# A change to a kernel

A Trainium2 kernel in raw Bass. Each change is traced through the code before it is run; then its result is given, and at the end why.

## The inputs

From the reference program:

~~~python
kernel_name = 'mk_decoder_preln_d1_seqx_r4_3ad1a2'
~~~

The reference program's inputs, by name, type and shape:

~~~text
x: float32 [4, 1024, 256]
ctx_1024: float32 [4, 77, 256]
mask_BxSxS2_ik1: int32 [4, 1024, 77]
L0_attn_Wq: float32 [256, 256]
L0_attn_bq: float32 [256]
L0_attn_Wk: float32 [256, 64]
L0_attn_bk: float32 [64]
L0_attn_Wv: float32 [256, 64]
L0_attn_bv: float32 [64]
L0_attn_Wo: float32 [256, 256]
L0_attn_bo: float32 [256]
L0_xattn_Wq: float32 [16, 256, 64]
L0_xattn_Wk: float32 [16, 256, 64]
L0_xattn_Wv: float32 [16, 256, 64]
L0_xattn_Wo: float32 [1024, 256]
L0_ffn_ln_scale: float32 [256]
L0_ffn_ln_bias: float32 [256]
L0_ffn_gate_w: float32 [8, 256]
L0_ffn_Wg: float32 [8, 256, 512]
L0_ffn_Wu: float32 [8, 256, 512]
L0_ffn_Wd: float32 [8, 512, 256]
L0_ffn_sWg: float32 [256, 512]
L0_ffn_sWu: float32 [256, 512]
L0_ffn_sWd: float32 [512, 256]
~~~

## The kernel

This version passes the check below. Parts that the changes do not touch are left out, as marked.

~~~python
import concourse.bass as bass
from concourse import mybir
from contextlib import ExitStack
F32 = mybir.dt.float32
BF16 = mybir.dt.bfloat16
I32 = mybir.dt.int32
U32 = mybir.dt.uint32
ALU = mybir.AluOpType
ACT = mybir.ActivationFunctionType
AX = mybir.AxisListType
P = 128
D = 256
KD = D // P
B = 4
S = 1024
TB = S // P
NT = B * TB
LN_EPS = 1e-5
QUAD = 4
NH = 16
NKV = 4
GH = NH // NKV
HD = D // NH
NG = B * NKV
SCALE = HD ** -0.5
NE = 8
TOP = 2
# ... lines 28 to 30 left out
VW = 32
# ... lines 32 to 34 left out
HALF = 512
# ... lines 36 to 38 left out
NU = GH * TB
def at(i, per, plus):
    return i * per + plus
def peeled(i, below):
    return isinstance(i, int) and i < below
def staggered(eng, n, lags, step):
    depth = max(lags) + 1
    low = depth + 1 + (depth + 1) % 2
    for s in range(low):
        step(lambda lag, s=s: (s - lag, (s - lag) % 2) if 0 <= s - lag < n else None)
    if low < n:
        with eng.Fori(low // 2, n // 2) as j:
            for e in range(2):
                step(lambda lag, j=j, e=e: (j * 2 + (e - lag), (e - lag) % 2))
    for s in range(n, n + depth - 1):
        step(lambda lag, s=s: (s - lag, (s - lag) % 2) if 0 <= s - lag < n else None)
# ... lines 55 to 65 left out
    X, ident, VA, q_parts, k_parts = T["X"], T["ident"], T["VA"], T["q_parts"], T["k_parts"]
    with ExitStack() as ctx:
        def sb(name, shape, dt=F32):
            return ctx.enter_context(nc.sbuf_tensor(name, shape, dt))
        def sem(name):
            return ctx.enter_context(nc.semaphore(name))
# ... lines 72 to 76 left out
        stats = sb("stats", [P, 2, QUAD, 6])
        mean_var = sb("mean_var", [P, 2, QUAD, 2])
        var_eps = sb("var_eps", [P, 2, QUAD])
        neg_half = sb("neg_half", [P, QUAD])
        rstd = sb("rstd", [P, 2, QUAD])
# ... lines 82 to 85 left out
        psT = ctx.enter_context(nc.psum_tensor("psT", [P, 2, HALF], F32))
        psQ = ctx.enter_context(nc.psum_tensor("psQ", [P, 3, HALF], F32))
        psV = ctx.enter_context(nc.psum_tensor("psV", [P, 2, HALF], F32))
        NQ = NT // QUAD
# ... lines 90 to 93 left out
        stats_done = sem("stats_done")
        mv_done = sem("mv_done")
        veps_done = sem("veps_done")
        rstd_done = sem("rstd_done")
# ... lines 98 to 111 left out
        block = ctx.enter_context(nc.Block())
# ... lines 113 to 195 left out
                        dve.sem_inc(T["waited_dve"], 1)
                    dve.wait_ge(stats_done, at(i, QUAD, QUAD))
                    dve.sem_inc(T["waited_dve"], 1)
# ... lines 199 to 295 left out
        def sb(name, shape, dt=F32):
            return ctx.enter_context(nc.sbuf_tensor(name, shape, dt))
        def sem(name):
            return ctx.enter_context(nc.semaphore(name))
# ... lines 300 to 302 left out
        neg_max = sb("neg_max", [P, NU])
# ... lines 304 to 315 left out
        neg_done = sem("neg_done")
# ... lines 317 to 324 left out
        exp_done = sem("exp_done")
# ... lines 326 to 329 left out
        block = ctx.enter_context(nc.Block())
# ... lines 331 to 422 left out
            def exps(i):
                for c in range(TB):
                    for h in range(GH):
                        u = c * GH + h
                        act.wait_ge(b_done, count(i, NU, u + 1))
                        if c >= 2 or not (isinstance(i, int) and i < 1):
                            if h == 0:
                                act.wait_ge(pv_done, count(i, TB, c - 1))
                        act.activation(PT[:, c % 2, h, :], psB[:, u % 2, :, :].rearrange("p a n -> p (a n)"), ACT.Exp,
                                       scale=SCALE).then_inc(exp_done, 1)
                    if c == 0 and not (isinstance(i, int) and i < 1):
                        take_out(count(i, 1, -1))
# ... lines 435 to 504 left out
XH = 16
XD = 64
SC = 77
XW = XH * XD
NPR = XH // 2
NPK = -(-XH * SC // P)
SBANKS = [(0, 6), (6, 6), (12, 4)]
XSCALE = XD ** -0.5
NEG = -1e10
NEG_RAW = NEG / XSCALE
def phase_self_out(nc, T):
    X, OU, ident = T["X"], T["OU"], T["ident"]
    with ExitStack() as ctx:
        def sb(name, shape, dt=F32):
            return ctx.enter_context(nc.sbuf_tensor(name, shape, dt))
        def sem(name):
            return ctx.enter_context(nc.semaphore(name))
        wo = sb("wo_sb", [P, KD, D])
        bo = sb("bo_sb", [P, D])
        OT = sb("OT", [P, 2, NKV, P])
        recip = sb("recip", [P, 2, NH])
        ON = sb("ON", [P, 2, D])
        ONT = sb("ONT", [P, 2, KD, P])
        psR = ctx.enter_context(nc.psum_tensor("psR", [P, 2, HALF], F32))
        psU = ctx.enter_context(nc.psum_tensor("psU", [P, 2, HALF], F32))
        psY = ctx.enter_context(nc.psum_tensor("psY", [P, 2, HALF], F32))
        w_in = sem("so_w_in")
# ... lines 532 to 534 left out
        recip_done = sem("so_recip_done")
# ... lines 536 to 540 left out
        block = ctx.enter_context(nc.Block())
# ... lines 542 to 557 left out
        def _(pool):
            pool.wait_ge(w_in, 32)
            with pool.Fori(0, NT) as i:
                pool.tensor_tensor(X[:, i, :], X[:, i, :], bo[:, :], ALU.add).then_inc(bias_added, 1)
                pool.wait_ge(bias_added, at(i, 1, 1))
# ... lines 563 to 592 left out
        def _(dve):
            def step(tile):
                if t := tile(0):
                    i, e = t
                    rows = psR[:, e, :].rearrange("p (h r) -> p h r", r=VW)
# ... lines 598 to 613 left out
        def _(act):
            def copy(i, e):
                act.wait_ge(turned, at(i, 1, 1))
                if not peeled(i, 2):
                    act.wait_ge(y_done, at(i, 1, -1))
                act.activation(ONT[:, e, :, :], psU[:, e, 0:D].rearrange("p (k n) -> p k n", k=KD), ACT.Copy).then_inc(turned_in, 1)
            copy(0, 0)
            copy(1, 1)
            with act.Fori(1, NT // 2) as j:
                copy(j * 2, 0)
                copy(j * 2 + 1, 1)
def phase_context(nc, T):
    ident, MX, VO = T["ident"], T["MX"], T["VO"]
    with ExitStack() as ctx:
        def sb(name, shape, dt=F32):
            return ctx.enter_context(nc.sbuf_tensor(name, shape, dt))
        def sem(name):
            return ctx.enter_context(nc.semaphore(name))
        wk = sb("wkx_sb", [P, KD, XW])
        wv = sb("wvx_sb", [P, KD, XW])
        wqT = sb("wqxT_sb", [P, NPR, D])
        wo = sb("wox_sb", [P, NPR, D])
# ... lines 636 to 642 stand in the diff
        psM = ctx.enter_context(nc.psum_tensor("psMc", [P, 3, HALF], F32))
        wk_in, wv_in, wq_in, wo_in = (sem(f"cx_w{n}_in") for n in "kvqo")
        cleared = sem("cx_cleared")
# ... lines 646 to 650 left out
        prod_done = sem("cx_prod_done")
        prod_in = [sem("cx_prod_in_act"), sem("cx_prod_in_dve")]
        block = ctx.enter_context(nc.Block())
        NMX = KD * len(SBANKS)
        NPROD = NMX + NPK // 2
        def product_out(b, v):
            u = NPROD * b + v
            if v < NMX:
                k, n = divmod(v, len(SBANKS))
                first, heads = SBANKS[n]
# ... lines 661 to 664 left out
        def _(sp):
            for b in range(B):
                if b >= 2:
                    sp.wait_ge(turned, b - 1)
                sp.dma_start(cx[:, b % 2, :], T["ctx"][b, :, :]).then_inc(c_in[b % 2], 16)
                if b == 0:
                    sp.dma_start(wk[:, :, :], T["Wkx"].rearrange("(k p) n -> p k n", p=P)).then_inc(wk_in, 16)
                    sp.dma_start(wv[:, :, :], T["Wvx"].rearrange("(k p) n -> p k n", p=P)).then_inc(wv_in, 16)
                    sp.dma_start(wqT[:, :, :], T["WqxT"].rearrange("(k p) n -> p k n", p=P)).then_inc(wq_in, 16)
# ... lines 674 to 680 stand in the diff
                pe.wait_ge(c_in[b % 2], 16 * (b // 2 + 1))
                if b:
                    pe.wait_ge(turned_in, b)
                for k in range(KD):
                    mm = pe.transpose(psT[:, 0, k * SC:(k + 1) * SC], cx[:, b % 2, k * P:(k + 1) * P], ident[0:SC, 0:SC])
                mm.then_inc(turned, 1)
                pe.wait_ge(turned_in, b + 1)
                for w, w_in, psum, done, read in ((wk, wk_in, psK, k_done, k_in), (wv, wv_in, psV, v_done, v_in)):
                    if b == 0:
                        pe.wait_ge(w_in, 16)
# ... lines 691 to 698 left out
            def products(b):
                for v in range(NPROD):
# ... lines 701 to 709 left out
                    if v < NMX:
                        k, n = divmod(v, len(SBANKS))
                        first, heads = SBANKS[n]
                        for r in range(heads // 2):
                            mm = pe.matmul(psM[:, u % 3, r * 2 * SC:(r + 1) * 2 * SC], wqT[:, first // 2 + r, k * P:(k + 1) * P],
                                           KX[:, b % 2, first // 2 + r, :], start=True, stop=True)
                    else:
                        for half in range(2):
                            c = 2 * (v - NMX) + half
# ... lines 719 to 725 stand in the diff
            for b in range(B):
                if b + 1 < B:
                    prepare(b + 1)
                products(b)
        @block.vector
        def _(dve):
# ... lines 732 to 742 stand in the diff
                    u = NPROD * b + v
                    if u % 2 == 1:
                        to, source = product_out(b, v)
                        dve.wait_ge(prod_done, u + 1)
# ... lines 747 to 756 stand in the diff
            def prepare(b):
                act.wait_ge(turned, b + 1)
                if b:
                    act.wait_ge(v_done, 2 * b)
                act.activation(cxT[:, :, :], psT[:, 0, 0:KD * SC].rearrange("p (k n) -> p k n", n=SC), ACT.Copy).then_inc(turned_in, 1)
                for q in range(2):
                    act.wait_ge(k_done, 2 * b + q + 1)
                    if b >= 2:
                        act.wait_ge(prod_done, NPROD * (b - 2) + NMX)
                    for half in range(2):
                        rows = slice(half * XD, (half + 1) * XD)
                        act.activation(KX[rows, b % 2, 4 * q:4 * q + 4, half * SC:(half + 1) * SC],
                                       psK[rows, q, 0:4 * SC].rearrange("p (r n) -> p r n", n=SC), ACT.Copy).then_inc(k_in, 1)
            def take_in(b):
                for v in range(NPROD):
                    u = NPROD * b + v
                    if u % 2 == 0:
                        to, source = product_out(b, v)
                        act.wait_ge(prod_done, u + 1)
                        act.activation(to, source, ACT.Copy).then_inc(prod_in[0], 1)
            act.wait_ge(cleared, 2)
            prepare(0)
            for b in range(B):
                if b + 1 < B:
# ... lines 781 to 787 stand in the diff
        def sem(name):
            return ctx.enter_context(nc.semaphore(name))
        mask = sb("mask_sb", [P, 2, SC], I32)
        stats = sb("x_stats", [P, 2, 6])
        mean_var = sb("x_mean_var", [P, 2, 2])
        var_eps = sb("x_var_eps", [P, 2])
        neg_half = sb("x_neg_half", [P, 1])
# ... lines 795 to 813 stand in the diff
        veps_done = sem("x_veps_done")
        rstd_done = sem("x_rstd_done")
        xn_done = sem("x_xn_done")
# ... lines 817 to 823 stand in the diff
        scaled = sem("x_scaled")
# ... lines 825 to 836 stand in the diff
                    sp.wait_ge(s_in, at(i, 3, -3))
                sp.dma_start(mask[:, e, :], mk[i, :, :]).then_inc(mask_in[e], 16)
            load(0, 0)
            load(1, 1)
            with sp.Fori(1, NT // 2) as j:
                load(j * 2, 0)
                load(j * 2 + 1, 1)
            for e in range(2):
                sp.wait_ge(mask_in[e], 16 * (NT // 2))
        @block.gpsimd
# ... lines 847 to 868 stand in the diff
                def scores(banks):
                    if t := tile(L_S):
                        i, e = t
                        pe.wait_ge(xt_in, at(i, 1, 1))
                        for n in banks:
                            first, heads = SBANKS[n]
                            if not peeled(i, 1):
                                pe.wait_ge(s_in, at(i, 3, n - 2))
                            for k in range(KD):
                                mm = pe.matmul(psS[:, n, 0:heads * SC], xnT[:, e, k, :], MX[:, i // TB, k, first * SC:(first + heads) * SC],
                                               start=(k == 0), stop=(k == KD - 1))
                            mm.then_inc(s_done, 1)
                scores([0, 1])
                if t := tile(L_E):
                    i, e = t
                    pe.wait_ge(scaled, at(i, 1, 1))
                    for n, (first, tiles) in enumerate(EBANKS):
# ... lines 886 to 892 stand in the diff
                    i, e = t
                    if not peeled(i, 1):
                        pe.wait_ge(xt_in, at(i, 1, 0))
                    pe.wait_ge(xn_done, at(i, 1, 1))
# ... lines 897 to 902 stand in the diff
                        pe.wait_ge(y_in, at(i, 1, 0))
                    for c in range(NPK):
                        if c % 4 == 0:
# ... lines 906 to 928 stand in the diff
                    dve.wait_ge(stats_done, at(i, 1, 1))
                    dve.sem_inc(T["waited_dve"], 1)
                    dve.bn_aggr(mean_var[:, e, :], stats[:, e, :]).then_inc(mv_done, 1)
                    dve.wait_ge(mv_done, at(i, 1, 1))
                    dve.tensor_scalar(var_eps[:, e:e + 1], mean_var[:, e, 1:2], LN_EPS, None, ALU.add).then_inc(veps_done, 1)
                if t := tile(L_S):
                    i, e = t
                    dve.wait_ge(filled, at(i, 1, 1))
                    dve.wait_ge(mask_in[e], at(i - e, 8, 16))
# ... lines 938 to 955 stand in the diff
                    if not peeled(i, 2):
# ... lines 957 to 966 stand in the diff
                        act.wait_ge(e_done, at(i, 3, n + 1))
                        if n == 0 and not peeled(i, 1):
# ... lines 969 to 1131 stand in the diff
    return ([sem("x_even"), sem("x_odd")],) + tuple(sem(name) for name in (
        "t_done", "t_in", "g_done", "u_done", "silu_done", "h_done", "ht_done", "ht_in", "y_done", "y_in"))
def shared_half(nc, T, first, base, pool_beside, dve_beside=None, sync_beside=None):
    X, XF, ident = T["X"], T["XF"], T["ident"]
    N = NT // 2
    tag = f"s{first}"
    with ExitStack() as ctx:
        def sb(name, shape, dt=F32):
            return ctx.enter_context(nc.sbuf_tensor(f"{tag}_{name}", shape, dt))
        def psum(name, banks):
            return ctx.enter_context(nc.psum_tensor(f"{tag}_{name}", [P, banks, HALF], F32))
        def sem(name):
            return ctx.enter_context(nc.semaphore(f"{tag}_{name}"))
# ... lines 1145 to 1152 left out
        psG, psU, psT, psH, psY = psum("psG", 2), psum("psU", 2), psum("psT", 1), psum("psH", 1), psum("psY", 2)
        w_in = sem("w_in")
        x_in, t_done, t_in, g_done, u_done, silu_done, h_done, ht_done, ht_in, y_done, y_in = T["tile_sems"]
        block = ctx.enter_context(nc.Block())
# ... lines 1157 to 1180 left out
        def _(pool):
            pool_beside(pool)
# ... lines 1183 to 1261 left out
def phase_scatter(nc, T):
    XF, POS, xs = T["XF"], T["POS"], T["xs"]
    with nc.semaphore("scattered") as scattered:
# ... lines 1265 to 1271 left out
def phase_route(nc, T):
    LG, W12, POS, tile_expert = T["LG"], T["W12"], T["POS"], T["tile_expert"]
    with ExitStack() as ctx:
        def sb(name, shape, dt=F32):
            return ctx.enter_context(nc.sbuf_tensor(name, shape, dt))
        def sem(name):
            return ctx.enter_context(nc.semaphore(name))
# ... lines 1279 to 1288 left out
        both = sb("r_both", A3)
        den = sb("r_den", [P, NT])
        before = sb("r_before", [P, P])
# ... lines 1292 to 1302 left out
        const = sem("r_const")
        step_done = sem("r_step_done")
        max_off = sem("r_max_off")
        exp_done = sem("r_exp_done")
        chosen_done = sem("r_chosen_done")
        counted = sem("r_counted")
        slots_done = sem("r_slots_done")
        block = ctx.enter_context(nc.Block())
        def over_e(ap):
# ... lines 1312 to 1317 stand in the diff
            pool.wait_ge(const, 1)
            pool.affine_select(out=before[:, :], in_=ones[:, :], compare_op=ALU.is_gt, fill=0.0,
                               base=0, pattern=[[1, P]], channel_multiplier=-1).then_inc(const, 1)
            pool.wait_ge(const, 2)
            pool.iota(order[:, :], [[-1, NE]], base=NE, channel_multiplier=0,
                      allow_small_or_imprecise_dtypes=True).then_inc(const, 1)
            pool.wait_ge(const, 3)
            pool.iota(tile_no[:, :], [[1, NTM]], base=0, channel_multiplier=0,
                      allow_small_or_imprecise_dtypes=True).then_inc(const, 1)
        @block.scalar
        def _(act):
            act.wait_ge(max_off, 1)
            act.activation(ex[:, :, :], ex[:, :, :], ACT.Exp).then_inc(exp_done, 1)
        @block.tensor
        def _(pe):
            pe.wait_ge(const, 2)
            pe.wait_ge(chosen_done, 1)
            flat = both[:, :, :].rearrange("p t e -> p (t e)")
            pe.matmul(ps[:, 0, :, :].rearrange("p t e -> p (t e)"), before[:, :], flat, start=True, stop=True)
            pe.matmul(ps[:, 1, :, :].rearrange("p t e -> p (t e)"), ones[:, :], flat, start=True, stop=True).then_inc(counted, 1)
# ... lines 1338 to 1395 left out
def phase_experts(nc, T):
    base = NT // 2
    ident, WG, WU, WD, tile_expert, xs, ys = (T[k] for k in ("ident", "WG", "WU", "WD", "tile_expert", "xs", "ys"))
    with ExitStack() as ctx:
        def sb(name, shape, dt=F32):
            return ctx.enter_context(nc.sbuf_tensor(name, shape, dt))
        def sem(name):
            return ctx.enter_context(nc.semaphore(name))
# ... lines 1404 to 1409 left out
        psG = ctx.enter_context(nc.psum_tensor("m_psG", [P, 2, HALF], F32))
        psU = ctx.enter_context(nc.psum_tensor("m_psU", [P, 2, HALF], F32))
        psT = ctx.enter_context(nc.psum_tensor("m_psT", [P, 1, HALF], F32))
        psH = ctx.enter_context(nc.psum_tensor("m_psH", [P, 1, HALF], F32))
        psY = ctx.enter_context(nc.psum_tensor("m_psY", [P, 2, HALF], F32))
        x_in, t_done, t_in, g_done, u_done, silu_done, h_done, ht_done, ht_in, y_done, y_in = T["tile_sems"]
        y_out = [sem("m_y_out_even"), sem("m_y_out_odd")]
        block = ctx.enter_context(nc.Block())
# ... lines 1418 to 1420 left out
        def _(sp):
            def load(i, e):
                if not peeled(i, 2):
                    sp.wait_ge(t_done, at(i, 1, base - 1))
                sp.dma_start(xt[:, e, :], xs_t[i, :, :]).then_inc(x_in[e], 16)
            load(0, 0)
            load(1, 1)
            with sp.Fori(1, NTM // 2) as j:
                load(j * 2, 0)
                load(j * 2 + 1, 1)
            for e in range(2):
                sp.wait_ge(x_in[e], 8 * (base + NTM))
        @block.gpsimd
        def _(pool):
            def store(i, e):
                pool.wait_ge(y_in, at(i, 1, base + 1))
                pool.dma_start(ys_t[i, :, :], yt[:, e, :]).then_inc(y_out[e], 16)
            with pool.Fori(0, NTM // 2) as j:
                store(j * 2, 0)
                store(j * 2 + 1, 1)
            for e in range(2):
                pool.wait_ge(y_out[e], 16 * (NTM // 2))
# ... lines 1443 to 1523 left out
def phase_combine(nc, T):
    X, W12, POS, ys, out = T["X"], T["W12"], T["POS"], T["ys"], T["out"]
    with ExitStack() as ctx:
        def sem(name):
            return ctx.enter_context(nc.semaphore(name))
        NB = 4
        rows = ctx.enter_context(nc.sbuf_tensor("c_rows", [P, TOP, NB, D], F32))
        gathered = [sem(f"c_gathered{n}") for n in range(NB)]
        first = sem("c_first")
# ... lines 1533 to 1543 left out
        def add(dve, i, e):
# ... lines 1545 to 1559 left out
def decoder_layer(nc, T):
    with ExitStack() as ctx:
        def dram(name, shape, dt):
            return nc.dram_tensor(name, shape, dt, kind="Internal").ap()
        def sb(stack, name, shape, dt=F32):
            T[name] = stack.enter_context(nc.sbuf_tensor(name, shape, dt))
# ... lines 1566 to 1570 left out
        T["waited_dve"] = ctx.enter_context(nc.semaphore("waited_dve"))
        T["waited_pool"] = ctx.enter_context(nc.semaphore("waited_pool"))
        sb(ctx, "X", [P, NT, D])
        sb(ctx, "ident", [P, P])
        with ExitStack() as attention:
            sb(attention, "VA", [P, NG, TB, VW])
            sb(attention, "OU", [P, NKV, B * S])
            with ExitStack() as stacks:
                sb(stacks, "QS", [P, SLOTS, GH, S], BF16)
                sb(stacks, "KS", [P, SLOTS, S], BF16)
                T["loaded"] = [stacks.enter_context(nc.semaphore(f"loaded_{e}")) for e in ("even", "odd")]
# ... lines 1582 to 1594 stand in the diff
        sb(ctx, "WG", [P, NE, KD, FI])
        sb(ctx, "WU", [P, NE, KD, FI])
# ... lines 1597 to 1603 stand in the diff
        phase_combine(nc, T)
def kernel(**inputs):
    import numpy as np
    import concourse.bacc as bacc
    from concourse.bass_utils import run_bass_kernel_spmd
    def rows(name):
# ... lines 1610 to 1617 left out
    wo = np.asarray(inputs["L0_attn_Wo"]).reshape(GH, NKV, HD, D).transpose(1, 0, 2, 3)
# ... lines 1619 to 1633 left out
    T = {name: nc.dram_tensor(f"in_{name}", a.shape, mybir.dt.from_np(a.dtype), kind="ExternalInput").ap()
         for name, a in arrays.items()}
# ... lines 1636 to 1639 left out
~~~

## The check

Each version is built for the chip and then run in the instruction-level simulator with its race detector on. The run must end, and the outputs must be finite and agree with the reference within bounds. A version can fail by a data race, a semaphore race, a deadlock, NaN or inf, wrong values, a read of memory that it has not written, or a refusal by the build. The simulator fills memory that was never written with NaN and refuses most reads of bytes that still belong to an earlier tile. The race detector takes semaphore waits and drains, with what follows from them, as order. Queue order serves between TensorE's matmuls and transposes, except in the row-tile case below; on another engine it does not order a compute instruction's write after an earlier compute instruction's read, whatever the distance. It also counts as data races, when nothing orders them, two engines on one PSUM bank and 32-partition quadrant, reads included; two matmuls from different row tiles of one tiling mode into one bank and quadrant; and two Pool instructions in which different Q7 cores both read or both write the same 16 partitions, the cores being counted from each operand's start partition. A wait on an engine's compute instruction covers its earlier compute instructions. Most reads of SBUF or PSUM bytes last written under another tensor's name are refused, padding included.

## Change 1, to the kernel above

~~~diff
--- before.py
+++ after.py
@@ -636,7 +636,7 @@
         cx = sb("cx", [SC, 2, D])
         cxT = sb("cxT", [P, KD, SC])
         KX = sb("cx_keys", [P, 2, NPR, 2 * SC])
-        VZ = sb("cx_values", [P, 2, NPR, P + 2 * SC + P])
+        VZ = sb("cx_values", [P, NPR, P + 2 * SC + P])
         psT = ctx.enter_context(nc.psum_tensor("psTc", [P, 1, HALF], F32))
         psK = ctx.enter_context(nc.psum_tensor("psKc", [P, 2, HALF], F32))
         psV = ctx.enter_context(nc.psum_tensor("psVc", [P, 2, HALF], F32))
@@ -674,7 +674,7 @@
                     sp.dma_start(wo[:, :, :], T["Wox"].rearrange("(k p) n -> p k n", p=P)).then_inc(wo_in, 16)
         @block.gpsimd
         def _(pool):
-            pool.memset(VZ[:, :, :, :], 0.0).then_inc(cleared, 1)
+            pool.memset(VZ[:, :, :], 0.0).then_inc(cleared, 1)
         @block.tensor
         def _(pe):
             def prepare(b):
@@ -719,7 +719,7 @@
                             pairs = [r for r in range(NPR) if 2 * SC * r < P * (c + 1) and 2 * SC * (r + 1) > P * c]
                             for r in pairs:
                                 window = P * c - 2 * SC * r + P
-                                mm = pe.matmul(psM[:, u % 3, half * D:(half + 1) * D], VZ[:, b % 2, r, window:window + P], wo[:, r, :],
+                                mm = pe.matmul(psM[:, u % 3, half * D:(half + 1) * D], VZ[:, r, window:window + P], wo[:, r, :],
                                                start=(r == pairs[0]), stop=(r == pairs[-1]))
                     mm.then_inc(prod_done, 1)
             prepare(0)
@@ -732,11 +732,11 @@
             def prepare(b):
                 for q in range(2):
                     dve.wait_ge(v_done, 2 * b + q + 1)
-                    if b >= 2:
-                        dve.wait_ge(prod_done, NPROD * (b - 1))
+                    if b:
+                        dve.wait_ge(prod_done, NPROD * b)
                     for half in range(2):
                         rows = slice(half * XD, (half + 1) * XD)
-                        dve.tensor_copy(VZ[rows, b % 2, 4 * q:4 * q + 4, P + half * SC:P + (half + 1) * SC],
+                        dve.tensor_copy(VZ[rows, 4 * q:4 * q + 4, P + half * SC:P + (half + 1) * SC],
                                         psV[rows, q, 0:4 * SC].rearrange("p (r n) -> p r n", n=SC)).then_inc(v_in, 1)
             def take_in(b):
                 for v in range(NPROD):
@@ -747,10 +747,8 @@
                         dve.tensor_copy(to, source).then_inc(prod_in[1], 1)
             dve.memset(KX[:, :, :, :], 0.0).then_inc(cleared, 1)
             dve.wait_ge(cleared, 2)
-            prepare(0)
             for b in range(B):
-                if b + 1 < B:
-                    prepare(b + 1)
+                prepare(b)
                 take_in(b)
         @block.scalar
         def _(act):
@@ -781,7 +779,7 @@
                     prepare(b + 1)
                 take_in(b)
 def phase_cross(nc, T):
-    X, ident, MX, VO = T["X"], T["ident"], T["MX"], T["VO"]
+    X, XF, LG, ident, MX, VO = T["X"], T["XF"], T["LG"], T["ident"], T["MX"], T["VO"]
     with ExitStack() as ctx:
         def sb(name, shape, dt=F32):
             return ctx.enter_context(nc.sbuf_tensor(name, shape, dt))
@@ -795,19 +793,38 @@
         rstd = sb("x_rstd", [P, 2])
         xn = sb("x_xn", [P, 2, D])
         xnT = sb("x_xnT", [P, 2, KD, P])
-        SX = sb("x_scores", [P, 2, NPK * P])
-        row_max = sb("x_row_max", [P, XH])
-        row_sum = sb("x_row_sum", [P, XH])
+        SX = sb("x_scores", [P, 2, XH * SC])
+        PX = sb("x_probs", [P, 2, NPK * P])
+        row_max = sb("x_row_max", [P, 2, XH])
+        neg_max = sb("x_neg_max", [P, 2, XH])
+        row_sum = sb("x_row_sum", [P, 2, XH])
         recip = sb("x_recip", [P, XH])
         ET = sb("x_ET", [P, NPK, P])
+        gate = sb("gate_sb", [P, KD, NE])
+        affine = sb("affine_sb", [P, 2, KD])
+        n_stats = sb("n_stats", [P, 2, 2, 6])
+        n_mean_var = sb("n_mean_var", [P, 2, 2, 2])
+        n_var_eps = sb("n_var_eps", [P, 2, 2])
+        n_rstd = sb("n_rstd", [P, 2, 2])
+        xr = sb("n_xr", [P, 2, D])
+        xrT = sb("n_xrT", [P, 2, KD, P])
         psS = ctx.enter_context(nc.psum_tensor("psS", [P, 3, HALF], F32))
         psE = ctx.enter_context(nc.psum_tensor("psE", [P, 3, HALF], F32))
         psX = ctx.enter_context(nc.psum_tensor("psX", [P, 1, HALF], F32))
         psY = ctx.enter_context(nc.psum_tensor("psYx", [P, 1, HALF], F32))
-        L_LN, L_XT, L_S, L_SM, L_E, L_Y = 0, 1, 2, 3, 4, 5
+        L_LN, L_XT, L_S, L_SM, L_E, L_Y, L_XF, L_XR, L_RT, L_LM, L_LG = LAGS = range(11)
+        RX, LX = slice(D, 2 * D), slice(D, D + NE)
         EBANKS = [(0, 4), (4, 4), (8, NPK - 8)]
         mask_in = [sem("x_mask_in_even"), sem("x_mask_in_odd")]
         const = sem("x_const")
+        w_in = sem("n_w_in")
+        n_stats_done = [sem("n_stats1"), sem("n_stats2")]
+        n_mv_done = [sem("n_mv1"), sem("n_mv2")]
+        n_veps_done = [sem("n_veps1"), sem("n_veps2")]
+        n_rstd_done = [sem("n_rstd1"), sem("n_rstd2")]
+        xf_done, xr_done = sem("n_xf_done"), sem("n_xr_done")
+        rt_done, rt_in = sem("n_rt_done"), sem("n_rt_in")
+        l_done, l_in = sem("n_l_done"), sem("n_l_in")
         filled = sem("x_filled")
         stats_done = sem("x_stats_done")
         mv_done = sem("x_mv_done")
@@ -817,7 +834,7 @@
         xt_done, xt_in = sem("x_xt_done"), sem("x_xt_in")
         s_done, s_in = sem("x_s_done"), sem("x_s_in")
         max_done = sem("x_max_done")
-        sub_done = sem("x_sub_done")
+        neg_done = sem("x_neg_done")
         exp_done = sem("x_exp_done")
         sum_done = sem("x_sum_done")
         recip_done = sem("x_recip_done")
@@ -825,12 +842,14 @@
         e_done, e_in = sem("x_e_done"), sem("x_e_in")
         y_done, y_in = sem("x_y_done"), sem("x_y_in")
         block = ctx.enter_context(nc.Block())
-        def by_head(e):
-            return SX[:, e, 0:XH * SC].rearrange("p (h n) -> p h n", n=SC)
+        def by_head(A, e):
+            return A[:, e, 0:XH * SC].rearrange("p (h n) -> p h n", n=SC)
         def over_keys(ap):
             return ap.rearrange("p (h a) -> p h a", a=1).to_broadcast([P, XH, SC])
         @block.sync
         def _(sp):
+            sp.dma_start(gate[:, :, :], T["gateT"].rearrange("(k p) n -> p k n", p=P)).then_inc(w_in, 16)
+            sp.dma_start(affine[:, :, :], T["affine"]).then_inc(w_in, 16)
             mk = T["mask"].rearrange("b (t p) n -> (b t) p n", p=P)
             def load(i, e):
                 if not peeled(i, 2):
@@ -847,22 +866,28 @@
         def _(pool):
             pool.memset(neg_half[:, :], -0.5).then_inc(const, 1)
             pool.wait_ge(const, 1)
-            pool.memset(SX[:, :, XH * SC:NPK * P], 0.0).then_inc(const, 1)
+            pool.memset(PX[:, :, XH * SC:NPK * P], 0.0).then_inc(const, 1)
             pool.wait_ge(const, 2)
             def step(tile):
                 if t := tile(L_S):
                     i, e = t
                     if not peeled(i, 2):
-                        pool.wait_ge(e_done, at(i, 3, -3))
+                        pool.wait_ge(exp_done, at(i, XH, -XH))
                         pool.sem_inc(T["waited_pool"], 1)
-                    pool.memset(SX[:, e, 0:XH * SC], NEG_RAW).then_inc(filled, 1)
+                    pool.memset(SX[:, e, :], NEG_RAW).then_inc(filled, 1)
                     pool.wait_ge(filled, at(i, 1, 1))
                 if t := tile(L_LN):
                     i, e = t
                     pool.wait_ge(veps_done, at(i, 1, 1))
                     pool.tensor_tensor(rstd[:, e:e + 1], var_eps[:, e:e + 1], neg_half[:, :], ALU.pow).then_inc(rstd_done, 1)
                     pool.wait_ge(rstd_done, at(i, 1, 1))
-            staggered(pool, NT, range(6), step)
+                for n, lag in enumerate((L_Y, L_XF)):
+                    if t := tile(lag):
+                        i, e = t
+                        pool.wait_ge(n_veps_done[n], at(i, 1, 1))
+                        pool.tensor_tensor(n_rstd[:, n, e:e + 1], n_var_eps[:, n, e:e + 1], neg_half[:, :], ALU.pow).then_inc(n_rstd_done[n], 1)
+                        pool.wait_ge(n_rstd_done[n], at(i, 1, 1))
+            staggered(pool, NT, LAGS, step)
         @block.tensor
         def _(pe):
             def step(tile):
@@ -886,7 +911,7 @@
                         if not peeled(i, 1):
                             pe.wait_ge(e_in, at(i, 3, n - 2))
                         for c in range(tiles):
-                            mm = pe.transpose(psE[:, n, c * P:(c + 1) * P], SX[:, e, (first + c) * P:(first + c + 1) * P], ident[:, :])
+                            mm = pe.transpose(psE[:, n, c * P:(c + 1) * P], PX[:, e, (first + c) * P:(first + c + 1) * P], ident[:, :])
                         mm.then_inc(e_done, 1)
                 scores([2])
                 if t := tile(L_XT):
@@ -897,6 +922,24 @@
                     for k in range(KD):
                         mm = pe.transpose(psX[:, 0, k * P:(k + 1) * P], xn[:, e, k * P:(k + 1) * P], ident[:, :])
                     mm.then_inc(xt_done, 1)
+                if t := tile(L_RT):
+                    i, e = t
+                    if not peeled(i, 1):
+                        pe.wait_ge(rt_in, at(i, 1, 0))
+                    pe.wait_ge(xr_done, at(i, 1, 1))
+                    for k in range(KD):
+                        mm = pe.transpose(psX[:, 0, RX][:, k * P:(k + 1) * P], xr[:, e, k * P:(k + 1) * P], ident[:, :])
+                    mm.then_inc(rt_done, 1)
+                if t := tile(L_LM):
+                    i, e = t
+                    if isinstance(i, int) and i == 0:
+                        pe.wait_ge(w_in, 32)
+                    pe.wait_ge(rt_in, at(i, 1, 1))
+                    if not peeled(i, 1):
+                        pe.wait_ge(l_in, at(i, 1, 0))
+                    for k in range(KD):
+                        mm = pe.matmul(psY[:, 0, LX], xrT[:, e, k, :], gate[:, k, :], start=(k == 0), stop=(k == KD - 1))
+                    mm.then_inc(l_done, 1)
                 if t := tile(L_E):
                     i, e = t
                     if not peeled(i, 1):
@@ -906,23 +949,40 @@
                             pe.wait_ge(e_in, at(i, 3, c // 4 + 1))
                         mm = pe.matmul(psY[:, 0, 0:D], ET[:, c, :], VO[:, i // TB, c, :], start=(c == 0), stop=(c == NPK - 1))
                     mm.then_inc(y_done, 1)
-            staggered(pe, NT, range(6), step)
+            staggered(pe, NT, LAGS, step)
         @block.vector
         def _(dve):
             dve.wait_ge(const, 2)
+            def n_statistics(n, i, e, source):
+                dve.bn_stats(n_stats[:, n, e, :], source[:, i, :]).then_inc(n_stats_done[n], 1)
+                dve.wait_ge(n_stats_done[n], at(i, 1, 1))
+                dve.sem_inc(T["waited_dve"], 1)
+                dve.bn_aggr(n_mean_var[:, n, e, :], n_stats[:, n, e, :]).then_inc(n_mv_done[n], 1)
+                dve.wait_ge(n_mv_done[n], at(i, 1, 1))
+                dve.tensor_scalar(n_var_eps[:, n, e:e + 1], n_mean_var[:, n, e, 1:2], LN_EPS, None, ALU.add).then_inc(n_veps_done[n], 1)
             def step(tile):
                 if t := tile(L_SM):
                     i, e = t
                     dve.wait_ge(s_in, at(i, 3, 3))
-                    if not peeled(i, 1):
-                        dve.wait_ge(sub_done, at(i, 1, 0))
-                    dve.tensor_reduce(row_max[:, :], by_head(e), axis=AX.X, op=ALU.max).then_inc(max_done, 1)
+                    dve.tensor_reduce(row_max[:, e, :], by_head(SX, e), axis=AX.X, op=ALU.max).then_inc(max_done, 1)
                     dve.wait_ge(max_done, at(i, 1, 1))
-                    dve.tensor_tensor(by_head(e), by_head(e), over_keys(row_max[:, :]), ALU.subtract).then_inc(sub_done, 1)
+                    if not peeled(i, 2):
+                        dve.wait_ge(exp_done, at(i, XH, -XH))
+                    dve.tensor_scalar(neg_max[:, e, :], row_max[:, e, :], -XSCALE, None, ALU.mult).then_inc(neg_done, 1)
+                if t := tile(L_E):
+                    i, e = t
+                    dve.wait_ge(exp_done, at(i, XH, XH))
+                    dve.reciprocal(recip[:, :], row_sum[:, e, :]).then_inc(recip_done, 1)
+                    dve.wait_ge(recip_done, at(i, 1, 1))
+                    dve.tensor_tensor(by_head(PX, e), by_head(PX, e), over_keys(recip[:, :]), ALU.mult).then_inc(scaled, 1)
                 if t := tile(L_Y):
                     i, e = t
                     dve.wait_ge(y_done, at(i, 1, 1))
                     dve.tensor_tensor(X[:, i, :], psY[:, 0, 0:D], X[:, i, :], ALU.add).then_inc(y_in, 1)
+                    dve.wait_ge(y_in, at(i, 1, 1))
+                    if not peeled(i, 2):
+                        dve.wait_ge(xf_done, at(i, 1, -1))
+                    n_statistics(0, i, e, X)
                 if t := tile(L_LN):
                     i, e = t
                     dve.bn_stats(stats[:, e, :], X[:, i, :]).then_inc(stats_done, 1)
@@ -938,18 +998,9 @@
                     for n, (first, heads) in enumerate(SBANKS):
                         dve.wait_ge(s_done, at(i, 3, n + 1))
                         dve.sem_inc(T["waited_dve"], 1)
-                        dve.copy_predicated(by_head(e)[:, first:first + heads, :],
+                        dve.copy_predicated(by_head(SX, e)[:, first:first + heads, :],
                                             mask[:, e, :].rearrange("p (a n) -> p a n", a=1).to_broadcast([P, heads, SC]),
                                             psS[:, n, 0:heads * SC].rearrange("p (h n) -> p h n", n=SC)).then_inc(s_in, 1)
-                if t := tile(L_SM):
-                    i, e = t
-                    dve.wait_ge(exp_done, at(i, 1, 1))
-                    dve.tensor_reduce(row_sum[:, :], by_head(e), axis=AX.X, op=ALU.add).then_inc(sum_done, 1)
-                    dve.wait_ge(sum_done, at(i, 1, 1))
-                    dve.reciprocal(recip[:, :], row_sum[:, :]).then_inc(recip_done, 1)
-                    dve.wait_ge(recip_done, at(i, 1, 1))
-                    dve.tensor_tensor(by_head(e), by_head(e), over_keys(recip[:, :]), ALU.mult).then_inc(scaled, 1)
-                    dve.wait_ge(scaled, at(i, 1, 1))
                 if t := tile(L_LN):
                     i, e = t
                     dve.wait_ge(rstd_done, at(i, 1, 1))
@@ -957,10 +1008,41 @@
                         dve.wait_ge(xt_done, at(i, 1, -1))
                     dve.tensor_scalar(xn[:, e, :], X[:, i, :], mean_var[:, e, 0:1], rstd[:, e:e + 1],
                                       ALU.subtract, ALU.mult).then_inc(xn_done, 1)
-            staggered(dve, NT, range(6), step)
+                if t := tile(L_XR):
+                    i, e = t
+                    dve.wait_ge(n_rstd_done[1], at(i, 1, 1))
+                    if not peeled(i, 2):
+                        dve.wait_ge(rt_done, at(i, 1, -1))
+                    dve.tensor_scalar(xr[:, e, :], XF[:, i, :], n_mean_var[:, 1, e, 0:1], n_rstd[:, 1, e:e + 1],
+                                      ALU.subtract, ALU.mult).then_inc(xr_done, 1)
+                if t := tile(L_XF):
+                    i, e = t
+                    dve.wait_ge(n_rstd_done[0], at(i, 1, 1))
+                    dve.tensor_scalar(XF[:, i, :], X[:, i, :], n_mean_var[:, 0, e, 0:1], n_rstd[:, 0, e:e + 1],
+                                      ALU.subtract, ALU.mult).then_inc(xf_done, 1)
+                    dve.wait_ge(xf_done, at(i, 1, 1))
+                    if not peeled(i, 2):
+                        dve.wait_ge(xr_done, at(i, 1, -1))
+                    n_statistics(1, i, e, XF)
+                if t := tile(L_LG):
+                    i, e = t
+                    dve.wait_ge(l_done, at(i, 1, 1))
+                    dve.tensor_copy(LG[:, i, :], psY[:, 0, LX]).then_inc(l_in, 1)
+            staggered(dve, NT, LAGS, step)
         @block.scalar
         def _(act):
             def step(tile):
+                def exps(heads):
+                    if t := tile(L_SM):
+                        i, e = t
+                        act.wait_ge(neg_done, at(i, 1, 1))
+                        if heads[0] == 0 and not peeled(i, 2):
+                            act.wait_ge(e_done, at(i, 3, -3))
+                        for h in heads:
+                            cols = slice(h * SC, (h + 1) * SC)
+                            act.activation(PX[:, e, cols], SX[:, e, cols], ACT.Exp, scale=XSCALE, bias=neg_max[:, e, h:h + 1],
+                                           accum_out=row_sum[:, e, h:h + 1]).then_inc(exp_done, 1)
+                exps(range(0, XH // 2))
                 if t := tile(L_E):
                     i, e = t
                     for n, (first, tiles) in enumerate(EBANKS):
@@ -969,163 +1051,28 @@
                             act.wait_ge(y_done, at(i, 1, 0))
                         act.activation(ET[:, first:first + tiles, :], psE[:, n, 0:tiles * P].rearrange("p (c n) -> p c n", n=P),
                                        ACT.Copy).then_inc(e_in, 1)
-                if t := tile(L_SM):
-                    i, e = t
-                    act.wait_ge(sub_done, at(i, 1, 1))
-                    act.activation(SX[:, e, 0:XH * SC], SX[:, e, 0:XH * SC], ACT.Exp, scale=XSCALE).then_inc(exp_done, 1)
                 if t := tile(L_XT):
                     i, e = t
                     act.wait_ge(xt_done, at(i, 1, 1))
                     if not peeled(i, 2):
                         act.wait_ge(s_done, at(i, 3, -3))
                     act.activation(xnT[:, e, :, :], psX[:, 0, 0:D].rearrange("p (k n) -> p k n", n=P), ACT.Copy).then_inc(xt_in, 1)
-            staggered(act, NT, range(6), step)
+                if t := tile(L_RT):
+                    i, e = t
+                    if isinstance(i, int) and i == 0:
+                        act.wait_ge(w_in, 32)
+                    act.wait_ge(rt_done, at(i, 1, 1))
+                    if not peeled(i, 2):
+                        act.wait_ge(l_done, at(i, 1, -1))
+                    for k in range(KD):
+                        ins = act.activation(xrT[:, e, k, :], psX[:, 0, RX][:, k * P:(k + 1) * P], ACT.Identity,
+                                             scale=affine[:, 0, k:k + 1], bias=affine[:, 1, k:k + 1])
+                    ins.then_inc(rt_in, 1)
+                exps(range(XH // 2, XH))
+            staggered(act, NT, LAGS, step)
 FI = 512
 KF = FI // P
 TOPK_EPS = 1e-5
-def phase_norm(nc, T):
-    X, XF, LG, ident = T["X"], T["XF"], T["LG"], T["ident"]
-    WG, WU, WD = T["WG"], T["WU"], T["WD"]
-    with ExitStack() as ctx:
-        def sb(name, shape, dt=F32):
-            return ctx.enter_context(nc.sbuf_tensor(name, shape, dt))
-        def sem(name):
-            return ctx.enter_context(nc.semaphore(name))
-        gate = sb("gate_sb", [P, KD, NE])
-        affine = sb("affine_sb", [P, 2, KD])
-        stats = sb("n_stats", [P, 2, 2, QUAD, 6])
-        mean_var = sb("n_mean_var", [P, 2, 2, QUAD, 2])
-        var_eps = sb("n_var_eps", [P, 2, 2, QUAD])
-        neg_half = sb("n_neg_half", [P, QUAD])
-        rstd = sb("n_rstd", [P, 2, 2, QUAD])
-        shift = sb("n_shift", [P, 2, QUAD])
-        xr = sb("n_xr", [P, 2, QUAD, D])
-        xrT = sb("n_xrT", [P, 2, KD, QUAD * P])
-        psT = ctx.enter_context(nc.psum_tensor("n_psT", [P, 2, KD, QUAD * P], F32))
-        psL = ctx.enter_context(nc.psum_tensor("n_psL", [P, 2, HALF], F32))
-        w_in = sem("n_w_in")
-        const = sem("n_const")
-        stats_done = [sem("n_stats1"), sem("n_stats2")]
-        mv_done = [sem("n_mv1"), sem("n_mv2")]
-        veps_done = [sem("n_veps1"), sem("n_veps2")]
-        rstd_done = [sem("n_rstd1"), sem("n_rstd2")]
-        shift_done = sem("n_shift_done")
-        xf_done, xr_done = sem("n_xf_done"), sem("n_xr_done")
-        t_done, xr_in = sem("n_t_done"), sem("n_xr_in")
-        l_done, l_in = sem("n_l_done"), sem("n_l_in")
-        block = ctx.enter_context(nc.Block())
-        NQ = NT // QUAD
-        @block.sync
-        def _(sp):
-            sp.dma_start(gate[:, :, :], T["gateT"].rearrange("(k p) n -> p k n", p=P)).then_inc(w_in, 16)
-            sp.dma_start(affine[:, :, :], T["affine"]).then_inc(w_in, 16)
-            for x in range(NE):
-                sp.dma_start(WG[:, x, :, :], T["Wg"][x, :, :].rearrange("(k p) n -> p k n", p=P)).then_inc(T["experts_in"], 16)
-                sp.dma_start(WU[:, x, :, :], T["Wu"][x, :, :].rearrange("(k p) n -> p k n", p=P)).then_inc(T["experts_in"], 16)
-                sp.dma_start(WD[:, x, :, :], T["Wd"][x, :, :].rearrange("(k p) n -> p k n", p=P)).then_inc(T["experts_in"], 16)
-        @block.gpsimd
-        def _(pool):
-            pool.memset(neg_half[:, :], -0.5).then_inc(const, 1)
-            pool.wait_ge(const, 1)
-            def step(quad):
-                for which in range(2):
-                    if t := quad(2 * which):
-                        i, e = t
-                        pool.wait_ge(veps_done[which], at(i, 1, 1))
-                        pool.tensor_tensor(rstd[:, which, e, :], var_eps[:, which, e, :], neg_half[:, :],
-                                           ALU.pow).then_inc(rstd_done[which], 1)
-                        pool.wait_ge(rstd_done[which], at(i, 1, 1))
-            staggered(pool, NQ, range(6), step)
-        @block.tensor
-        def _(pe):
-            pe.wait_ge(w_in, 16 * 2)
-            def step(quad):
-                if t := quad(5):
-                    i, e = t
-                    pe.wait_ge(xr_in, at(i, 1, 1))
-                    if not peeled(i, 2):
-                        pe.wait_ge(l_in, at(i, 1, -1))
-                    for q in range(QUAD):
-                        for k in range(KD):
-                            mm = pe.matmul(psL[:, e, q * NE:(q + 1) * NE], xrT[:, e, k, q * P:(q + 1) * P], gate[:, k, :],
-                                           start=(k == 0), stop=(k == KD - 1))
-                    mm.then_inc(l_done, 1)
-                if t := quad(4):
-                    i, e = t
-                    pe.wait_ge(xr_done, at(i, QUAD, QUAD))
-                    if not peeled(i, 2):
-                        pe.wait_ge(xr_in, at(i, 1, -1))
-                    for q in range(QUAD):
-                        for k in range(KD):
-                            mm = pe.transpose(psT[:, e, k, q * P:(q + 1) * P], xr[:, e, q, k * P:(k + 1) * P], ident[:, :])
-                    mm.then_inc(t_done, 1)
-            staggered(pe, NQ, range(6), step)
-        @block.vector
-        def _(dve):
-            def statistics(i, e, which, source):
-                for q in range(QUAD):
-                    dve.bn_stats(stats[:, which, e, q, :], source[:, i * QUAD + q, :]).then_inc(stats_done[which], 1)
-                dve.wait_ge(stats_done[which], at(i, QUAD, QUAD))
-                dve.sem_inc(T["waited_dve"], 1)
-                for q in range(QUAD):
-                    dve.bn_aggr(mean_var[:, which, e, q, :], stats[:, which, e, q, :]).then_inc(mv_done[which], 1)
-                dve.wait_ge(mv_done[which], at(i, QUAD, QUAD))
-                dve.tensor_scalar(var_eps[:, which, e, :], mean_var[:, which, e, :, 1], LN_EPS, None,
-                                  ALU.add).then_inc(veps_done[which], 1)
-            def step(quad):
-                if t := quad(1):
-                    i, e = t
-                    dve.wait_ge(rstd_done[0], at(i, 1, 1))
-                    dve.scalar_tensor_tensor(shift[:, e, :], mean_var[:, 0, e, :, 0], -1.0, rstd[:, 0, e, :],
-                                             ALU.mult, ALU.mult).then_inc(shift_done, 1)
-                if t := quad(3):
-                    i, e = t
-                    dve.wait_ge(rstd_done[1], at(i, 1, 1))
-                    if not peeled(i, 2):
-                        dve.wait_ge(t_done, at(i, 1, -1))
-                    for q in range(QUAD):
-                        dve.tensor_scalar(xr[:, e, q, :], XF[:, i * QUAD + q, :], mean_var[:, 1, e, q, 0:1],
-                                          rstd[:, 1, e, q:q + 1], ALU.subtract, ALU.mult).then_inc(xr_done, 1)
-                if t := quad(0):
-                    i, e = t
-                    if not peeled(i, 2):
-                        dve.wait_ge(xf_done, at(i, QUAD, -QUAD))
-                        dve.sem_inc(T["waited_dve"], 1)
-                    statistics(i, e, 0, X)
-                if t := quad(2):
-                    i, e = t
-                    dve.wait_ge(xf_done, at(i, QUAD, QUAD))
-                    dve.sem_inc(T["waited_dve"], 1)
-                    if not peeled(i, 2):
-                        dve.wait_ge(xr_done, at(i, QUAD, -QUAD))
-                        dve.sem_inc(T["waited_dve"], 1)
-                    statistics(i, e, 1, XF)
-                if t := quad(5):
-                    i, e = t
-                    dve.wait_ge(l_done, at(i, 1, 1))
-                    dve.tensor_copy(LG[:, bass.ds(i * QUAD, QUAD), :],
-                                    psL[:, e, 0:QUAD * NE].rearrange("p (q n) -> p q n", n=NE)).then_inc(l_in, 1)
-            staggered(dve, NQ, range(6), step)
-        @block.scalar
-        def _(act):
-            act.wait_ge(w_in, 16 * 2)
-            def step(quad):
-                if t := quad(1):
-                    i, e = t
-                    act.wait_ge(shift_done, at(i, 1, 1))
-                    for q in range(QUAD):
-                        act.activation(XF[:, i * QUAD + q, :], X[:, i * QUAD + q, :], ACT.Identity, scale=rstd[:, 0, e, q:q + 1],
-                                       bias=shift[:, e, q:q + 1]).then_inc(xf_done, 1)
-                if t := quad(4):
-                    i, e = t
-                    act.wait_ge(t_done, at(i, 1, 1))
-                    if not peeled(i, 2):
-                        act.wait_ge(l_done, at(i, 1, -1))
-                    for k in range(KD):
-                        ins = act.activation(xrT[:, e, k, :], psT[:, e, k, :], ACT.Identity,
-                                             scale=affine[:, 0, k:k + 1], bias=affine[:, 1, k:k + 1])
-                    ins.then_inc(xr_in, 1)
-            staggered(act, NQ, range(6), step)
 def tile_semaphores(stack, nc):
     def sem(name):
         return stack.enter_context(nc.semaphore(f"tile_{name}"))
@@ -1312,6 +1259,12 @@
             return ap.rearrange("p (t a) -> p t a", a=1).to_broadcast(A3)
         def over_t(ap):
             return ap.rearrange("p (a e) -> p a e", a=1).to_broadcast(A3)
+        @block.sync
+        def _(sp):
+            for x in range(NE):
+                sp.dma_start(T["WG"][:, x, :, :], T["Wg"][x, :, :].rearrange("(k p) n -> p k n", p=P)).then_inc(T["experts_in"], 16)
+                sp.dma_start(T["WU"][:, x, :, :], T["Wu"][x, :, :].rearrange("(k p) n -> p k n", p=P)).then_inc(T["experts_in"], 16)
+                sp.dma_start(T["WD"][:, x, :, :], T["Wd"][x, :, :].rearrange("(k p) n -> p k n", p=P)).then_inc(T["experts_in"], 16)
         @block.gpsimd
         def _(pool):
             pool.memset(ones[:, :], 1.0).then_inc(const, 1)
@@ -1582,13 +1535,13 @@
                 phase_qkv(nc, T)
                 phase_attention(nc, T)
             phase_self_out(nc, T)
+        sb(ctx, "XF", [P, NT, D])
+        sb(ctx, "LG", [P, NT, NE])
         with ExitStack() as cross:
             sb(cross, "MX", [P, B, KD, XH * SC])
             sb(cross, "VO", [P, B, NPK, D])
             phase_context(nc, T)
             phase_cross(nc, T)
-        sb(ctx, "XF", [P, NT, D])
-        sb(ctx, "LG", [P, NT, NE])
         sb(ctx, "W12", [P, TOP, NT])
         sb(ctx, "POS", [P, TOP, NT], U32)
         sb(ctx, "tile_expert", [P, NTM], I32)
@@ -1597,7 +1550,6 @@
         sb(ctx, "WD", [P, NE, KF, D])
         T["experts_in"] = ctx.enter_context(nc.semaphore("experts_in"))
         T["tile_sems"] = tile_semaphores(ctx, nc)
-        phase_norm(nc, T)
         phase_route(nc, T)
         phase_scatter(nc, T)
         phase_experts(nc, T)
~~~

### Trace

1. Hunks, in order.
- `VZ` loses its `b % 2` axis in the declaration, the Pool memset and the PE matmul operand.
- DVE `prepare(b)` waits `prod_done >= NPROD * b`. The DVE loop becomes `prepare(b); take_in(b)`.
- `phase_cross` gains `XF`, `LG`, `PX`, `neg_max`, a two-slot `row_max` and `row_sum`, `gate`, `affine`, `n_*`, `xr`, `xrT`, eleven lags, `RX = 256:512`, `LX = 256:264` and new semaphores. `neg_done` replaces `sub_done`.
- SP loads `gate` and `affine` on `w_in`.
- Pool clears the `PX` tail, fills `SX` and computes `n_rstd`.
- PE transposes `PX`, transposes `xr` into `psX[:, 0, RX]` and writes logits into `psY[:, 0, LX]`.
- DVE: max, `neg_max`, reciprocal, scaling, two norms, and the `LG` copy.
- ACT: per-head exps with `accum_out`, and the `xrT` evacuation.
- `phase_norm` is removed and the expert loads move to `phase_route`. `XF` and `LG` are allocated before the `cross` stack.

2. Build: SBUF during `phase_context`, in bytes per partition.
- Outer tensors: X 32768, ident 512, XF 32768, LG 1024, MX 4·2·1232·4 = 39424, VO 4·10·256·4 = 40960 (`NPK` = 10). Sum 147456.
- Phase tensors: wk, wv, wqT, wo 32768, cx 2048, cxT 616, KX 9856, VZ 8·410·4 = 13120. Sum 58408.
- The total is 205864. The Trainium skill, "SBUF — State Buffer", gives about 208 KiB usable, which leaves about 7,000 bytes.
- During `phase_cross` the locals are SX 9856, PX 10240, ET 5120, four 2048-byte tiles, mask 616 and under 1 KiB of statistics, about 35 KB. With 147456 this stays near 183 KB.
- PSUM stays at 3+3+1+1 = 8 banks. The operands are legal: `bias` and `accum_out` are SBUF columns, and each DVE op has at most one PSUM input. Lines 1566 to 1570 are left out. The printed allocations fit.

3. `phase_context`, can the single `VZ` deadlock? `NMX` = 6 and `NPROD` = 11.
- PE order: `prepare(0)`, `prepare(1)`, `products(0)`, `prepare(2)`, `products(1)`, `prepare(3)`, `products(2)`, `products(3)`.
- DVE order: `prepare(0)`, `take_in(0)`, `prepare(1)` with `prod_done >= 11`, and so on.
- PE `prepare(b+1)` refills `psV`, so it needs DVE `prepare(b)`. PE `prepare(2)` follows `products(0)`, so `prod_done` = 11 is already reachable, and DVE `prepare(1)` can run.
- ACT `prepare(2)` waits `turned >= 3` and `v_done >= 4`. Both come from PE work that needs no later ACT work.
- The write of `VZ` for batch b waits for all 11·b earlier products, which closes the write-after-read.
- The PE waits on `v_in` in lines 691 to 698 and 701 to 709 are left out. The printed lines show no cycle.

4. `staggered` with eleven lags gives depth 11 and low 12, so steps 0 to 11 are peeled and `Fori(6, 16)` follows. The largest lag sees i = 12 − 10 = 2 inside the loop, so every `peeled(i, 2)` case and every `i == 0` case falls in a peeled step.

5. `phase_cross`, progress.
- DVE step s, L_SM, tile s−3: `exp_done >= 16i − 16` was met by ACT step s−2.
- DVE step s, L_E, tile s−4: `exp_done >= 16i + 16` needs ACT step s−1, which needs `neg_done` from DVE step s−1.
- ACT `exps(0..7)` for tile s−3 waits `e_done >= 3i − 3`, which is PE step s−1.
- PE L_RT waits `xr_done` from DVE step s−1. PE L_LM waits `l_in >= i`, the DVE L_LG of tile s−10 at the end of DVE step s. That block needs only `l_done` from PE step s−1, `s_done` from earlier in PE step s, and Pool results that need earlier DVE work.
- Every wait points backward, so this phase has no cycle.

6. `psX`, one bank, now has two users. PE writes columns 0:256 (L_XT, tile s−1) and then columns 256:512 (L_RT, tile s−8), both on all 128 partitions. ACT reads both. The Trainium skill, "PSUM — Partial Sum Buffer", states that two engines on one bank and quadrant collide even at disjoint columns. Is the L_RT write ordered against ACT's L_XT read?
- First trip: step 8, L_RT tile 0, L_XT tile 7.
- PE waits `xt_in >= 7` and `xn_done >= 8`, transposes into `psX[:, 0, 0:256]`, and `xt_done` reaches 8.
- PE L_RT is peeled, so it waits only `pe.wait_ge(xr_done, at(i, 1, 1))`, that is ≥ 1, from DVE step 7. It then writes `psX[:, 0, RX]`.
- ACT step 8 runs `act.wait_ge(xt_done, at(i, 1, 1))`, ≥ 8, and `s_done >= 18`, then reads `psX[:, 0, 0:D]`.
- ACT's read is not waiting on `rt_done`, because that wait comes in the next block. PE's write is not waiting on `xt_in >= 8`. The highest `xt_in` PE has seen is 7, from `scores` for tile 6.
- Does `xr_done` carry the order indirectly? DVE step 7 has waited on ACT only through `exp_done` from ACT step 6, well before the step-8 read.
- The PE write and the ACT read of one bank are therefore unordered.

7. Middle trip, step 20. PE L_RT for tile 12 waits `rt_in >= 12`, which is ACT step 19, and that covers only the L_XT copy of tile 18. The copy of tile 19 in ACT step 20 stays unordered with the write. In the other direction, `scores` and L_XT of PE step 21 wait `xt_in >= 20`, which ACT raises before its L_RT read of tile 12, so the step-21 L_XT write is also unordered with that read. The conflict repeats until L_XT ends at step 32.

8. `psY`, also one bank.
- PE L_LM for tile 0 at step 9 writes columns 256:264 after `w_in >= 32` and `rt_in >= 1`.
- DVE step 9 L_Y reads `psY[:, 0, 0:D]` for tile 4 after `y_done >= 5`. PE's `y_in` wait stands in the later L_E block. However, PE step 9 already waited `scaled >= 6` and `s_in >= 23` and `xn_done >= 9`, and `xn_done` 9 comes from DVE step 8. `s_in` for tile 7, bank 2, is `at(7, 3, 0)` = 21, also DVE step 8. `scaled` 6 precedes L_Y in DVE step 9. Nothing orders the pair, so this is a second bank conflict, one step later than step 6.
- At step 10, `l_in >= 1` from the end of DVE step 10 covers that step's L_Y read.

9. SBUF hazards, briefly.
- Pool's refill of `SX[:, e]` for tile i waits `exp_done >= 16(i − 1)`, which covers the exps of tile i−2 and, through `neg_done`, its max.
- `row_sum[:, e]` is rewritten by ACT for tile i+2 after `neg_done`, which DVE raises a step after its reciprocal of tile i and `recip_done` wait.
- `recip`: the removed `dve.wait_ge(scaled, ...)` leaves the next reciprocal's write to be ordered by other waits. `max_done` of the next step is waited on before it and covers earlier DVE instructions.
- The `PX` tail is cleared before `const >= 2`, which DVE waits on and passes to PE through `scaled`.
- `XF` and `LG` are written in full before `phase_route`. The expert loads still raise `experts_in`, and their consumers' waits are left out.

10. Weighing. The printed allocations fit with about 7 KB spare, and no printed wait forms a cycle. The first certain fault is the `psX` conflict at step 8, where PE's `RX` transposes run against ACT's copy of columns 0:256 in the same bank and quadrants with no wait between them. It holds on every schedule. The `psY` conflict at step 9 ranks behind it. The forecast is a data race.

Verdict before the run: it fails with a data race (chance of passing: 3 in 100).

### Result

The version failed with a data race.

~~~text
PsumBankConflict: PSUM bank conflict (core 0): Activation READ(psX) and the earlier PE WRITE(psX) both use PSUM bank 6, partitions 0-31, and nothing orders them: the earlier instruction is PE instruction #4946 and engine Activation is only synchronized with PE instructions through #4944.
Prior Instruction I-7449 :  PE Matmult out=[dt.float32@psX_set+384:[[512, 128], [1, 128]]] in=[dt.float32@ident_set:[[128, 128], [1, 128]], dt.float32@n_xr_set+128:[[512, 128], [1, 128]]] start_tensor_calc=True stop_tensor_calc=True is_transpose=True tile_size=(128, 128) tile_position=(0, 0)  update:S[n_rt_done]++1
Current Instruction I-9220 : ACT Activation wait:S[x_s_done]>=18 out=[dt.float32@x_xnT_set+256:[[512, 128], [1, 256]]] in=[dt.float32@psX_set:[[512, 128], [1, 256]], 0, 1, 0] func=ActivationFunctionType.Copy  update:S[x_xt_in]++1
~~~

## Trying a fix

Steps 6 and 7 of the trace hold. The reported PE write at `psX_set+384` is tile 0's last `RX` transpose; the ACT read waiting `x_s_done` >= 18 is tile 7's copy. A repair must order both directions on `psX`, and also step 8's `psY` start-up, where only tile 0 lacks the `l_in` wait.

~~~diff
--- before.py
+++ after.py
@@ -919,4 +919,6 @@
                     if not peeled(i, 1):
                         pe.wait_ge(xt_in, at(i, 1, 0))
+                    if r := tile(L_LM):
+                        pe.wait_ge(rt_in, at(r[0], 1, 1))
                     pe.wait_ge(xn_done, at(i, 1, 1))
                     for k in range(KD):
@@ -927,4 +929,6 @@
                     if not peeled(i, 1):
                         pe.wait_ge(rt_in, at(i, 1, 0))
+                    if x := tile(L_XT):
+                        pe.wait_ge(xt_in, at(x[0], 1, 1))
                     pe.wait_ge(xr_done, at(i, 1, 1))
                     for k in range(KD):
@@ -938,4 +942,6 @@
                     if not peeled(i, 1):
                         pe.wait_ge(l_in, at(i, 1, 0))
+                    if y := tile(L_Y):
+                        pe.wait_ge(y_in, at(y[0], 1, 1))
                     for k in range(KD):
                         mm = pe.matmul(psY[:, 0, LX], xrT[:, e, k, :], gate[:, k, :], start=(k == 0), stop=(k == KD - 1))
~~~

At step s the `RX` write now follows ACT's copy of tile s-1, and the next `psX` write follows ACT's read of tile s-8. The logits write follows DVE's add of tile s-5. The new waits could deadlock, but ACT's copy needs only PE work placed before L_RT and earlier results, and DVE's add needs `y_done` from step s-1. No memory is added. A fault in the left-out lines or in the new norm chain remains the main risk. Chance of passing: 86 in 100.

The patched version passed the check.

The pass shows both banks ordered; no run tested a hunk alone, nor the `psY` fault, and nothing ran on a chip. It cures, giving up the overlap of `RX` transposes with ACT's same-step copy. "must order both directions" is false: `scaled` already ordered the other, so the L_XT `rt_in` wait is redundant. Step 7 does not wholly hold. "needs only PE work" omits DVE's same-step `neg_done`.

## Why change 1 failed

The Trainium skill, "PSUM — Partial Sum Buffer", gives the rule: two engines on one bank and quadrant need an order, even at disjoint columns. Before the change `psX` had one tenant, and `pe.wait_ge(xt_in, at(i, 1, 0))` guarded each refill. By the same page, an overlap on a chip raises `PSUM_COLLISION` and mostly gives the reader wrong data (not run).

The trace in hindsight. The forecast was right. Step 6 named the reported pair.

Step 5, "needs only `l_done`…": reaching that block also needs `exp_done`, `y_done`, `xt_done`, `rt_done`, `mask_in`.

Step 7, "also unordered with that read": PE step 21 first waits `scaled >= 18`, which follows `exp_done >= 288`, raised in ACT step 20 after that read.

Step 8, "`s_in >= 23`": the highest is 21.

Step 9, "`max_done` of the next step is waited on": step 35, tile 31, has no `L_SM` block; the `y_in` wait of step 34 covers it.

Steps 2, 3 and 9 rested on left-out lines. The runs settle that the build fits and, with the patched version's pass, that `phase_context` and the rest run through. The `psY` conflict was never reported, since the patched version closes it together with the first.

To carry over. When a change places a second result in spare columns of a PSUM bank already in use, check that each access to that bank and quadrant is ordered against every access there by another engine, reads included, in every pipeline step that can overlap it, the peeled first trips included; disjoint columns give no order.
